# A change to a kernel

A Trainium2 kernel in Tile for eight cores. Each change is traced through the code before it is run; then its result is given, and at the end why.

## The kernel

This version passes the check below.

~~~python
import concourse.bass as bass
import concourse.tile as tile
from concourse import mybir
from concourse.masks import make_identity
from concourse.libnrt import PhysicalAddress, get_dma_mask_from_physical, logical_to_physical_core_id
from concourse.kernels.custom_comms.operand import DstId, remote_transfer
BF = mybir.dt.bfloat16
F32 = mybir.dt.float32
ACT = mybir.ActivationFunctionType
OP = mybir.AluOpType
AX = mybir.AxisListType
EPS = 1e-5
NCOEF = 14
NE = 16
def input_shard_spec():
    return {"x": (("core_a", "core_b", "hbm"), None, None, None)}
def kernel(tc, ins, outs):
    nc = tc.nc
    ins = {k: v[tuple(slice(None) for _ in v.shape)] for k, v in ins.items()}
    x = ins["x"]
    out = outs[0][:, :, :]
    with (
        tc.sbuf_pool(name="sb", bufs=1) as sb,
        tc.psum_pool(name="ps", bufs=1) as ps,
        tc.manual_schedule(engines={mybir.EngineType.PE, mybir.EngineType.Pool}),
    ):
        cnt = [0]
        def S(shape, dt=BF, name=None):
            cnt[0] += 1
            n = name or f"s{cnt[0]}"
            return sb.tile(shape, dt, name=n, tag=n)
        def P(bank, shape, dt=F32):
            cnt[0] += 1
            n = f"p{cnt[0]}"
            return ps.tile(shape, dt, name=n, tag=n, offset=bank * 2048)
        x_sb = S([128, 3, 512], name="x_sb")
        W_sb = S([128, 2, 3, 192], name="W_sb")
        wq_sb = S([96, 2, 768], name="wq_sb")
        wk_sb = S([96, 2, 768], name="wk_sb")
        wv_sb = S([96, 2, 768], name="wv_sb")
        wo_sb = S([128, 6, 192], name="wo_sb")
        gw_sb = S([97, 2, NE], name="gw_sb")
        fc1_sb = S([97, 2, NE, 384], name="fc1_sb")
        fc2_sb = S([128, NE, 3, 192], name="fc2_sb")
        ln_sb = S([32, 384], name="ln_sb")
        bo_sb = S([1, 2, 192], name="bo_sb")
        cs_sb = S([48, 192], name="cs_sb")
        ident = S([128, 128], name="ident")
        make_identity(nc, ident[:])
        xv = x.rearrange("b c (z p) w -> c b z (p w)", p=8)
        nc.sync.dma_start(out=x_sb[:, 0], in_=xv[0])
        nc.scalar.dma_start(out=x_sb[:, 1], in_=xv[1])
        nc.sync.dma_start(out=x_sb[:, 2], in_=xv[2])
        nc.gpsimd.dma_start(out=W_sb[:], in_=ins["L0_tok_W"].rearrange("(u q c) e -> q u c e", u=2, c=3))
        for t, n in ((wq_sb, "q"), (wk_sb, "k"), (wv_sb, "v")):
            nc.sync.dma_start(out=t[:], in_=ins["L0_attn_w_" + n].rearrange("(j p) n -> p j n", j=2))
        nc.gpsimd.dma_start(out=ln_sb[0:16], in_=ins["L0_ffn_ln_w"])
        nc.gpsimd.dma_start(out=ln_sb[16:32], in_=ins["L0_ffn_ln_b"])
        for t in range(2):
            nc.gpsimd.dma_start(out=bo_sb[:, t], in_=ins["L0_attn_b_o"].unsqueeze(0))
        f2v = ins["L0_ffn_fc2_w"].rearrange("e (p k) d -> p e k d", k=3)
        f1v = ins["L0_ffn_fc1_w"].rearrange("e (j p) h -> p j e h", j=2)
        def load2(c):
            es = slice(c * 4, c * 4 + 4)
            nc.sync.dma_start(out=fc2_sb[:, es], in_=f2v[:, es])
        def load1(c):
            es = slice(c * 4, c * 4 + 4)
            for j in range(2):
                nc.sync.dma_start(out=fc1_sb[0:96, j, es], in_=f1v[:, j, es])
        load2(0)
        nc.sync.dma_start(out=wo_sb[:], in_=ins["L0_attn_w_o"].rearrange("(k p) n -> p k n", p=128))
        load2(1)
        load1(0)
        load2(2)
        load1(1)
        load2(3)
        load1(2)
        load1(3)
        ones = S([1, 128], name="ones")
        warm = S([128, 512], name="warm")
        actw = S([128, 1], name="actw")
        mA = S([64, 128], name="mA")
        mB = S([64, 384], name="mB")
        nc.vector.memset(warm[:], 0.0)
        nc.scalar.activation(out=actw[:], in_=warm[:, 0:1], func=ACT.Exp)
        nc.gpsimd.dma_start(out=gw_sb[0:96], in_=ins["L0_ffn_gate_w"].rearrange("(j p) n -> p j n", j=2))
        nc.gpsimd.dma_start(out=gw_sb[96:97, 1], in_=ins["L0_ffn_gate_b"].unsqueeze(0))
        nc.gpsimd.dma_start(out=cs_sb[32:48], in_=ins["L0_ffn_fc2_b"])
        nc.gpsimd.dma_start(out=fc1_sb[96:97, 1], in_=ins["L0_ffn_fc1_b"].unsqueeze(0))
        nc.vector.memset(ones[:], 1.0)
        nc.vector.memset(mA[:], 0.0)
        nc.vector.memset(mB[:], 0.0)
        mAv = mA[:].rearrange("p (a h c) -> p a h c", h=2, c=16)
        mBv = mB[:].rearrange("p (a h c) -> p a h c", h=2, c=16)
        nc.vector.memset(mAv[0:1, :, 0], 1.0)
        nc.vector.memset(mAv[32:33, :, 1], 1.0)
        nc.vector.memset(mBv[0:1, :, 1], -1e30)
        nc.vector.memset(mBv[32:33, :, 0], -1e30)
        every = S([128, 8, 384], name="every")
        nc.vector.memset(every[:], 0.0)
        mhalf = S([128, 2], F32, name="mhalf")
        nc.gpsimd.memset(mhalf[:], -0.5)
        onesq = S([128, 128], name="onesq")
        nc.gpsimd.memset(onesq[:], 1.0)
        lnZ = S([128, 3, 544], name="lnZ")
        nc.gpsimd.memset(lnZ[:], 0.0)
        w2p = S([128, NE, 3, 194], name="w2p")
        nc.gpsimd.memset(w2p[:, :, :, 192:193], 1.0)
        h1T = S([97, 2, 256], name="h1T")
        nc.gpsimd.memset(h1T[96:97, :, :], 1.0)
        ge = S([128, 2, 20], F32, name="ge")
        g3 = S([128, 2, 8], F32, name="g3")
        comb = S([128, 2, NE], F32, name="comb")
        coef = S([128, 2, 48], name="coef")
        for i in range(5):
            nc.gpsimd.memset(ge[:, :, 15 + i:16 + i], -1.0 - i)
            nc.gpsimd.memset(g3[:, :, 3 + i:4 + i], -1.0 - i)
        nc.gpsimd.memset(comb[:, :, 0:1], 1.0)
        nc.gpsimd.memset(coef[:], 0.0)
        def evac(i, out, in_):
            (nc.vector.tensor_copy if i % 2 == 0 else nc.scalar.copy)(out=out, in_=in_)
        def warmup(n, bank):
            pw = P(bank, [128, 512])
            for _ in range(n):
                nc.tensor.matmul(pw[:], warm[:, 0:128], warm[:], start=True, stop=True)
        warmup(5, 7)
        p_h0T = P(3, [96, 2, 256])
        nc.tensor.matmul(
            p_h0T[:].rearrange("p j n -> p (j n)"), warm[:, 0:96], warm[:], start=True, stop=True
        )
        p_sc = [P(4, [128, 2, 512]), P(6, [128, 2, 512])]
        def mask(hf):
            for i in range(2):
                nc.tensor.matmul(p_sc[hf][:, i, 0:192], mA[:], mB[:, 0:192], start=True, stop=True)
        x2 = S([128, 3, 4, 128], name="x2")
        xT = S([128, 3, 2, 256], name="xT")
        pts = []
        for c in range(3):
            pt = P(c, [128, 4, 128], BF)
            pts.append(pt)
            nc.vector.tensor_copy(
                out=x2[:, c].rearrange("k w (p v) -> k w p v", p=8),
                in_=x_sb[:, c, :].rearrange("k (p w v) -> k w p v", p=8, w=4),
            )
            for wx in range(4):
                nc.tensor.transpose(pt[:, wx, :], x2[:, c, wx], ident[:])
            for u in range(2):
                dst = xT[:, c, u].rearrange("q (r w) -> q w r", w=4)
                evac(u + 1, dst, pt[:, :, u::2])
        for c in range(3):
            for u in range(2):
                for j in range(2):
                    i = c * 2 + u
                    nc.tensor.matmul(
                        p_h0T[:, j], W_sb[:, u, c, j * 96:j * 96 + 96], xT[:, c, u],
                        start=False, stop=i == 5, skip_group_check=True,
                    )
        h0T = S([96, 2, 256], name="h0T")
        for j in range(2):
            evac(j, h0T[:, j], p_h0T[:, j])
        mask(0)
        p_ln = P(1, [128, 3, 32], BF)
        for k in range(3):
            nc.tensor.transpose(p_ln[:, k], ln_sb[:, k::3], ident[0:32, 0:32])
        lnT = S([128, 3, 16], F32, name="lnT")
        nc.scalar.copy(out=lnT[:], in_=p_ln[:, :, 0:16])
        nc.scalar.copy(
            out=lnZ[:].rearrange("p k (e s) -> p k e s", s=34)[:, :, :, 0:2],
            in_=p_ln[:].rearrange("p k (w e) -> p k e w", w=2),
        )
        qk = S([128, 6, 2, 256], name="qk")
        def proj_qk(m, bank):
            pq = P(bank, [128, 2, 256])
            for i, w in enumerate((wq_sb, wk_sb)):
                for j in range(2):
                    nc.tensor.matmul(
                        pq[:, i], w[:, j, m * 128:m * 128 + 128], h0T[:, j], start=j == 0, stop=j == 1
                    )
            evac(0 if m in (1, 4) else 1, qk[:, m], pq[:])
        def scores(hf):
            for h in range(hf * 6, hf * 6 + 6):
                for t in range(2):
                    for g in range(4):
                        r = slice((h % 2) * 64, (h % 2) * 64 + 64)
                        cs = slice(t * 128 + g * 32, t * 128 + g * 32 + 32)
                        o = t * 96 + (h // 2 - hf * 3) * 32
                        nc.tensor.matmul(
                            p_sc[hf][g * 32:g * 32 + 32, h % 2, o:o + 32],
                            qk[r, h // 2, 0, cs], qk[r, h // 2, 1, cs],
                            start=False, stop=True, skip_group_check=True,
                        )
        mx = S([128, 2, 2, 6], F32, name="mx")
        sm = S([128, 2, 2, 6], F32, name="sm")
        sd = S([128, 2, 2, 6, 32], F32, name="sd")
        pe_ = S([128, 2, 2, 6, 32], name="pexp")
        pn = S([128, 2, 2, 6, 32], name="pnorm")
        pT = S([128, 2, 2, 6, 32], name="pT")
        def softmax1(hf):
            src = p_sc[hf][:, :, 0:192].rearrange("p i (a k) -> p i a k", k=32)
            nc.vector.tensor_reduce(out=mx[:, hf], in_=src, axis=AX.X, op=OP.max)
            nc.vector.tensor_tensor(
                out=sd[:, hf], in0=src, in1=mx[:, hf].unsqueeze(3).to_broadcast([128, 2, 6, 32]), op=OP.subtract
            )
            nc.scalar.activation(out=pe_[:, hf], in_=sd[:, hf], func=ACT.Exp, scale=0.125)
        def softmax2(hf):
            nc.vector.tensor_reduce(out=sm[:, hf], in_=pe_[:, hf], axis=AX.X, op=OP.add)
            nc.vector.reciprocal(out=sm[:, hf], in_=sm[:, hf])
            eng = nc.gpsimd if hf == 0 else nc.vector
            eng.tensor_tensor(
                out=pn[:, hf], in0=pe_[:, hf], in1=sm[:, hf].unsqueeze(3).to_broadcast([128, 2, 6, 32]), op=OP.mult
            )
        def softmax3(hf):
            nc.vector.transpose(
                out=pT[:, hf].rearrange("p i a b -> p (i a b)"), in_=pn[:, hf].rearrange("p i a b -> p (i a b)")
            )
        v_sb = S([128, 2, 768], name="v_sb")
        def proj_v(t, hf, bank):
            pv = P(bank, [128, 384])
            for j in range(2):
                nc.tensor.matmul(
                    pv[:], h0T[:, j, t * 128:t * 128 + 128], wv_sb[:, j, hf * 384:hf * 384 + 384],
                    start=j == 0, stop=j == 1,
                )
            nc.scalar.copy(out=v_sb[:, t, hf * 384:hf * 384 + 384], in_=pv[:])
        proj_qk(0, 0)
        proj_qk(1, 1)
        proj_qk(2, 2)
        proj_qk(3, 3)
        scores(0)
        softmax1(0)
        mask(1)
        proj_qk(4, 0)
        proj_qk(5, 1)
        proj_v(0, 0, 2)
        scores(1)
        softmax1(1)
        softmax2(0)
        softmax2(1)
        softmax3(0)
        softmax3(1)
        proj_v(1, 0, 0)
        proj_v(0, 1, 1)
        proj_v(1, 1, 0)
        nc.scalar.activation(out=actw[:], in_=pe_[:, 1, 0, 0, 0:1], func=ACT.Gelu)
        p_res = [P(3 - t, [128, 192]) for t in range(2)]
        for t in range(2):
            nc.tensor.matmul(p_res[t][:], ones[:], bo_sb[:, t], start=True, stop=False, skip_group_check=True)
            for i in range(6):
                c, u = divmod(i, 2)
                nc.tensor.matmul(
                    p_res[t][:], xT[:, c, u, t::2], W_sb[:, u, c, :], start=False, stop=False, skip_group_check=True
                )
        def cs_rows(pc, es, first, last):
            for e in es:
                for k in range(3):
                    nc.tensor.matmul(
                        pc[:], lnZ[:, k, e * 32:e * 32 + 32], fc2_sb[:, e, k],
                        start=e == first and k == 0, stop=e == last and k == 2, skip_group_check=True,
                    )
        def prep_w2(e, eng):
            if eng is nc.gpsimd:
                eng.tensor_tensor(
                    out=w2p[:, e, :, 0:192], in0=fc2_sb[:, e],
                    in1=lnT[:, :, e].unsqueeze(2).to_broadcast([128, 3, 192]), op=OP.mult,
                )
            else:
                for k in range(3):
                    eng.tensor_scalar_mul(out=w2p[:, e, k, 0:192], in0=fc2_sb[:, e, k], scalar1=lnT[:, k, e:e + 1])
        p_cs = P(7, [32, 192])
        cs_rows(p_cs, range(0, 6), 0, 11)
        for e in range(4):
            prep_w2(e, nc.gpsimd)
        OT = S([128, 6, 2, 4, 32], name="OT")
        p_o = [P(b, [128, 6, 2, 32]) for b in (0, 1, 4, 5)]
        for hf in range(2):
            for h in range(hf * 6, hf * 6 + 6):
                for t in range(2):
                    for g in range(4):
                        pr = slice(g * 32, g * 32 + 32)
                        nc.tensor.matmul(
                            p_o[g][(h % 2) * 64:(h % 2) * 64 + 64, h // 2, t],
                            v_sb[pr, t, h * 64:h * 64 + 64], pT[pr, hf, h % 2, t * 3 + h // 2 - hf * 3],
                            start=True, stop=True, skip_group_check=True, tile_position=(g * 32, (h % 2) * 64),
                        )
            for g in range(4):
                ks = slice(hf * 3, hf * 3 + 3)
                evac(g, OT[:, ks, :, g, :], p_o[g][:, ks])
        for t in range(2):
            for k in range(6):
                nc.tensor.matmul(
                    p_res[t][:], OT[:, k].rearrange("p a g q -> p (a g q)")[:, t::2], wo_sb[:, k],
                    start=False, stop=k == 5, skip_group_check=True,
                )
        def norm_stats(src, tag):
            st = S([128, 6], F32, name=tag + "st")
            ag = S([128, 2], F32, name=tag + "ag")
            rs = S([128, 1], F32, name=tag + "rs")
            nc.vector.bn_stats(out=st[:], in_=src)
            nc.vector.bn_aggr(out=ag[:], in_=st[:])
            nc.vector.tensor_scalar_add(out=rs[:], in0=ag[:, 1:2], scalar1=EPS)
            nc.gpsimd.tensor_tensor(out=rs[:], in0=rs[:], in1=mhalf[:, 0:1], op=OP.pow)
            return ag, rs
        def norm_apply(out_, src, st):
            nc.vector.tensor_scalar(
                out=out_, in0=src, scalar1=st[0][:, 0:1], scalar2=st[1][:], op0=OP.subtract, op1=OP.mult
            )
        acc = [S([128, 192], F32, name=f"acc{t}") for t in range(2)]
        h1b = S([128, 2, 192], name="h1b")
        cs_rows(p_cs, range(6, 12), 0, 11)
        nc.scalar.copy(out=cs_sb[0:32], in_=p_cs[:])
        st1 = [norm_stats(p_res[t][:], f"l1{t}") for t in range(2)]
        for t in range(2):
            norm_apply(h1b[:, t], p_res[t][:], st1[t])
        p_hT = P(6, [96, 2, 256], BF)
        for t in range(2):
            for j in range(2):
                nc.tensor.transpose(p_hT[:, j, t * 128:t * 128 + 128], h1b[:, t, j * 96:j * 96 + 96], ident[:])
        for j in range(2):
            evac(j, h1T[0:96, j], p_hT[:, j])
        for t in range(2):
            norm_apply(acc[t][:], p_res[t][:], st1[t])
        for e in (4, 5):
            prep_w2(e, nc.vector)
        av = S([128, NE, 2], F32, name="av")
        combr = S([128, NE, 2], F32, name="combr")
        coefm = coef[:, :, 0:32].rearrange("p t (e w) -> p e t w", w=2)
        gts = {}
        pgs = {}
        hb = P(0, [128, 6, 256])
        def fc1(e):
            ph = hb[:, (e % 2) * 3:(e % 2) * 3 + 3]
            for k in range(3):
                for j in range(2):
                    K = 96 + j
                    nc.tensor.matmul(
                        ph[:, k], fc1_sb[0:K, j, e, k::3], h1T[0:K, j], start=j == 0, stop=j == 1
                    )
            gt = sb.tile([128, 3, 256], BF, name="gt", tag="gt", bufs=4)
            nc.scalar.activation(out=gt[:], in_=ph, func=ACT.Gelu)
            g2 = sb.tile([128, 3, 256], BF, name="g2", tag="g2", bufs=4)
            if e % 2 == 0:
                nc.scalar.activation(out=g2[:], in_=gt[:], func=ACT.Square)
            else:
                nc.vector.tensor_tensor(out=g2[:], in0=gt[:], in1=gt[:], op=OP.mult)
            gts[e] = (gt, g2)
        def fc2(e):
            gt, g2 = gts[e]
            pgs[e] = P(4 + e % 4, [128, 2, 256])
            for t in range(2):
                for k in range(3):
                    nc.tensor.matmul(
                        pgs[e][:, t, 0:193], gt[:, k, t * 128:t * 128 + 128], w2p[:, e, k, 0:193],
                        start=k == 0, stop=k == 2, skip_group_check=True,
                    )
        def sumsq(e):
            gt, g2 = gts.pop(e)
            for t in range(2):
                for k in range(3):
                    nc.tensor.matmul(
                        pgs[e][:, t, 193:194], g2[:, k, t * 128:t * 128 + 128], onesq[:, 0:1],
                        start=k == 0, stop=k == 2, skip_group_check=True,
                    )
        def combine(e):
            pg = pgs.pop(e)
            sv = sb.tile([128, 2], F32, name="sv", tag="sv", bufs=3)
            w = sb.tile([128, 2], F32, name="w", tag="w", bufs=3)
            rr = sb.tile([128, 2], F32, name="rr", tag="rr", bufs=3)
            nc.vector.tensor_copy(out=sv[:], in_=pg[:, :, 192])
            nc.vector.scalar_tensor_tensor(
                out=w[:], in0=sv[:], scalar=-1.0 / 384, in1=sv[:], op0=OP.mult, op1=OP.mult
            )
            nc.vector.scalar_tensor_tensor(
                out=w[:], in0=w[:], scalar=384 * EPS, in1=pg[:, :, 193], op0=OP.add, op1=OP.add
            )
            nc.gpsimd.tensor_tensor(out=rr[:], in0=w[:], in1=mhalf[:], op=OP.pow)
            nc.vector.tensor_tensor(out=av[:, e], in0=rr[:], in1=combr[:, e], op=OP.mult)
            for t in range(2):
                nc.vector.scalar_tensor_tensor(
                    out=acc[t][:], in0=pg[:, t, 0:192], scalar=av[:, e, t:t + 1], in1=acc[t][:],
                    op0=OP.mult, op1=OP.add,
                )
            if e < NCOEF:
                nc.vector.scalar_tensor_tensor(
                    out=coefm[:, e, :, 0], in0=sv[:], scalar=-1.0 / 384, in1=av[:, e], op0=OP.mult, op1=OP.mult
                )
        p_g = P(6, [128, 2, 2, 128])
        pgv = [p_g[:, 1, t, 0:NE] for t in range(2)]
        for t in range(2):
            for j in range(2):
                K = 96 + j
                nc.tensor.matmul(
                    pgv[t], h1T[0:K, j, t * 128:t * 128 + 128], gw_sb[0:K, j], start=j == 0, stop=j == 1
                )
        ngm = S([128, 2], F32, name="ngm")
        gs = S([128, 2], F32, name="gs")
        gd = S([128, 2, 15], F32, name="gd")
        gth = S([128, 2, 15], F32, name="gth")
        gdn = S([128, 2, 15], F32, name="gdn")
        g8 = S([128, 2, 8], F32, name="g8")
        gr = S([128, 2, 20], F32, name="gr")
        gsrc = p_g[:, 1, :, 1:16]
        nc.vector.tensor_reduce(out=ngm[:], in_=gsrc, axis=AX.X, op=OP.max)
        nc.vector.tensor_tensor(
            out=gd[:], in0=gsrc, in1=ngm[:].unsqueeze(2).to_broadcast([128, 2, 15]), op=OP.subtract
        )
        nc.scalar.activation(out=gth[:], in_=gd[:], func=ACT.Tanh, scale=0.5)
        nc.vector.tensor_scalar(out=gdn[:], in0=gth[:], scalar1=-1.0, scalar2=1.0, op0=OP.mult, op1=OP.add)
        nc.vector.reciprocal(out=gdn[:], in_=gdn[:])
        nc.vector.scalar_tensor_tensor(
            out=ge[:, :, 0:15], in0=gth[:], scalar=1.0, in1=gdn[:], op0=OP.add, op1=OP.mult
        )
        nc.vector.tensor_reduce(out=gs[:], in_=ge[:, :, 0:15], axis=AX.X, op=OP.add)
        for t in range(2):
            nc.vector.max(out=g8[:, t], in_=ge[:, t, 0:15])
        nc.vector.tensor_copy(out=g3[:, :, 0:3], in_=g8[:, :, 0:3])
        for t in range(2):
            nc.vector.match_replace(out=gr[:, t], in_to_replace=g3[:, t], in_values=ge[:, t], imm_value=0.0)
        nc.vector.tensor_tensor(out=gr[:], in0=ge[:], in1=gr[:], op=OP.subtract)
        nc.vector.reciprocal(out=gs[:], in_=gs[:])
        nc.vector.tensor_tensor(
            out=comb[:, :, 1:16], in0=gr[:, :, 0:15], in1=gs[:].unsqueeze(2).to_broadcast([128, 2, 15]), op=OP.mult
        )
        combT = comb[:].rearrange("p t e -> p e t")
        nc.vector.tensor_scalar_mul(out=combr[:], in0=combT, scalar1=384.0 ** 0.5)
        nc.vector.tensor_copy(out=coefm[:, :, :, 1], in_=combT)
        nc.vector.tensor_copy(out=coef[:, :, 32:48], in_=comb[:])
        fc1(0)
        fc1(1)
        for e in range(NE):
            fc2(e)
            if e + 2 < NE:
                fc1(e + 2)
            sumsq(e)
            combine(e)
            if e + 6 < NE:
                prep_w2(e + 6, nc.vector if e % 3 == 2 else nc.gpsimd)
            if e == 4:
                p_c2 = P(3, [32, 192])
                cs_rows(p_c2, range(12, 16), 12, 15)
                nc.vector.tensor_tensor(out=cs_sb[0:32], in0=cs_sb[0:32], in1=p_c2[:], op=OP.add)
            if e in (10, 11):
                ce = e + 4
                p_mu = P(3, [128, 192])
                for k in range(3):
                    nc.tensor.matmul(p_mu[:], onesq[:], w2p[:, ce, k, 0:192], start=k == 0, stop=k == 2)
                nc.vector.scalar_tensor_tensor(
                    out=w2p[:, ce, :, 0:192], in0=p_mu[:].unsqueeze(1).to_broadcast([128, 3, 192]),
                    scalar=-1.0 / 384, in1=w2p[:, ce, :, 0:192], op0=OP.mult, op1=OP.add,
                )
            if e == NE - 2:
                p_fT = P(3, [48, 2, 128], BF)
                cT = S([48, 2, 128], name="cT")
                for t in range(2):
                    nc.tensor.transpose(p_fT[:, t], coef[:, t], ident[:])
                nc.scalar.copy(out=cT[:], in_=p_fT[:])
                p_f = [P(4 + t, [128, 192]) for t in range(2)]
                for t in range(2):
                    nc.tensor.matmul(p_f[t][:], cT[:, t], cs_sb[:], start=True, stop=True)
                    nc.vector.tensor_tensor(out=acc[t][:], in0=acc[t][:], in1=p_f[t][:], op=OP.add)
        fin = S([128, 2, 192], name="fin")
        st2 = [norm_stats(acc[t][:], f"l2{t}") for t in range(2)]
        for t in range(2):
            norm_apply(fin[:, t], acc[t][:], st2[t])
        fflat = fin[:].rearrange("p t d -> p (t d)")
        ov = out.rearrange("(r z) n d -> r (z n d)", r=8).rearrange("r (p f) -> p r f", p=128)
        with tc.collective(replica_groups=[list(range(8))], shared_outs=[every[:]], sems=1) as cc:
            for arm in tc.SwitchCoreId([mybir.EngineType.Pool], n=512):
                rank = arm.logical % 8
                base = arm.logical - rank
                n4 = arm.node_id_4
                phys = [logical_to_physical_core_id((base + r) % 128, n4, trn_type="TRN2") for r in range(8)]
                if rank:
                    pa = PhysicalAddress.from_phys(phys[0])
                    cc.remote_dma(
                        every[:, rank], fflat, remote_sem=cc.sems[0], pid=pa.pnc, routing_id=pa.rid,
                        dma_engine_mask=get_dma_mask_from_physical(phys[rank], phys[0]),
                    )
                else:
                    cc.wait_entry_barrier(synchronizes=[every[:]])
                    n = sum(bin(get_dma_mask_from_physical(p, phys[0])).count("1") for p in phys[1:])
                    cc.wait_inc(cc.sems[0], n, acquire=[every[:]])
        nc.sync.dma_start(out=ov[:, 0], in_=fflat)
        nc.sync.dma_start(out=ov[:, 1:4], in_=every[:, 1:4])
        nc.scalar.dma_start(out=ov[:, 4:8], in_=every[:, 4:8])
~~~

## The check

Each version is built for the chip and then run in the instruction-level simulator with its race detector on. The run must end, and the outputs must be finite and agree with the reference within bounds. A version can fail by a data race, a semaphore race, a deadlock, NaN or inf, wrong values, a read of memory that it has not written, or a refusal by the build. The simulator fills memory that was never written with NaN and refuses most reads of bytes that still belong to an earlier tile. Tile gives a tile its slot at its first write; tiles of one tag take their slots in the order in which the code first writes them, while other ready work may be reordered; a deadlock over slots is found when the kernel is built.

## Change 1, to the kernel above

~~~diff
--- before.py
+++ after.py
@@ -22,7 +22,7 @@
     with (
         tc.sbuf_pool(name="sb", bufs=1) as sb,
         tc.psum_pool(name="ps", bufs=1) as ps,
-        tc.manual_schedule(engines={mybir.EngineType.PE, mybir.EngineType.Pool}),
+        tc.manual_schedule(engines={mybir.EngineType.PE, mybir.EngineType.Pool, mybir.EngineType.DVE, mybir.EngineType.Activation}),
     ):
         cnt = [0]
         def S(shape, dt=BF, name=None):
@@ -46,12 +46,12 @@
         bo_sb = S([1, 2, 192], name="bo_sb")
         cs_sb = S([48, 192], name="cs_sb")
         ident = S([128, 128], name="ident")
-        make_identity(nc, ident[:])
         xv = x.rearrange("b c (z p) w -> c b z (p w)", p=8)
         nc.sync.dma_start(out=x_sb[:, 0], in_=xv[0])
         nc.scalar.dma_start(out=x_sb[:, 1], in_=xv[1])
-        nc.sync.dma_start(out=x_sb[:, 2], in_=xv[2])
-        nc.gpsimd.dma_start(out=W_sb[:], in_=ins["L0_tok_W"].rearrange("(u q c) e -> q u c e", u=2, c=3))
+        nc.gpsimd.dma_start(out=x_sb[:, 2], in_=xv[2])
+        make_identity(nc, ident[:])
+        nc.sync.dma_start(out=W_sb[:], in_=ins["L0_tok_W"].rearrange("(u q c) e -> q u c e", u=2, c=3))
         for t, n in ((wq_sb, "q"), (wk_sb, "k"), (wv_sb, "v")):
             nc.sync.dma_start(out=t[:], in_=ins["L0_attn_w_" + n].rearrange("(j p) n -> p j n", j=2))
         nc.gpsimd.dma_start(out=ln_sb[0:16], in_=ins["L0_ffn_ln_w"])
@@ -134,19 +134,23 @@
                 nc.tensor.matmul(p_sc[hf][:, i, 0:192], mA[:], mB[:, 0:192], start=True, stop=True)
         x2 = S([128, 3, 4, 128], name="x2")
         xT = S([128, 3, 2, 256], name="xT")
-        pts = []
-        for c in range(3):
-            pt = P(c, [128, 4, 128], BF)
-            pts.append(pt)
+        def relayout(c):
             nc.vector.tensor_copy(
                 out=x2[:, c].rearrange("k w (p v) -> k w p v", p=8),
                 in_=x_sb[:, c, :].rearrange("k (p w v) -> k w p v", p=8, w=4),
             )
+        def patch_t(c):
+            pt = P(c, [128, 4, 128], BF)
             for wx in range(4):
                 nc.tensor.transpose(pt[:, wx, :], x2[:, c, wx], ident[:])
             for u in range(2):
-                dst = xT[:, c, u].rearrange("q (r w) -> q w r", w=4)
-                evac(u + 1, dst, pt[:, :, u::2])
+                evac(u, xT[:, c, u].rearrange("q (r w) -> q w r", w=4), pt[:, :, u::2])
+        relayout(0)
+        relayout(1)
+        patch_t(0)
+        relayout(2)
+        patch_t(1)
+        patch_t(2)
         for c in range(3):
             for u in range(2):
                 for j in range(2):
@@ -159,15 +163,6 @@
         for j in range(2):
             evac(j, h0T[:, j], p_h0T[:, j])
         mask(0)
-        p_ln = P(1, [128, 3, 32], BF)
-        for k in range(3):
-            nc.tensor.transpose(p_ln[:, k], ln_sb[:, k::3], ident[0:32, 0:32])
-        lnT = S([128, 3, 16], F32, name="lnT")
-        nc.scalar.copy(out=lnT[:], in_=p_ln[:, :, 0:16])
-        nc.scalar.copy(
-            out=lnZ[:].rearrange("p k (e s) -> p k e s", s=34)[:, :, :, 0:2],
-            in_=p_ln[:].rearrange("p k (w e) -> p k e w", w=2),
-        )
         qk = S([128, 6, 2, 256], name="qk")
         def proj_qk(m, bank):
             pq = P(bank, [128, 2, 256])
@@ -176,7 +171,7 @@
                     nc.tensor.matmul(
                         pq[:, i], w[:, j, m * 128:m * 128 + 128], h0T[:, j], start=j == 0, stop=j == 1
                     )
-            evac(0 if m in (1, 4) else 1, qk[:, m], pq[:])
+            evac(0 if m == 1 else 1, qk[:, m], pq[:])
         def scores(hf):
             for h in range(hf * 6, hf * 6 + 6):
                 for t in range(2):
@@ -195,21 +190,20 @@
         pe_ = S([128, 2, 2, 6, 32], name="pexp")
         pn = S([128, 2, 2, 6, 32], name="pnorm")
         pT = S([128, 2, 2, 6, 32], name="pT")
-        def softmax1(hf):
+        def bc(a):
+            return a.unsqueeze(3).to_broadcast([128, 2, 6, 32])
+        def sm_max(hf):
             src = p_sc[hf][:, :, 0:192].rearrange("p i (a k) -> p i a k", k=32)
             nc.vector.tensor_reduce(out=mx[:, hf], in_=src, axis=AX.X, op=OP.max)
-            nc.vector.tensor_tensor(
-                out=sd[:, hf], in0=src, in1=mx[:, hf].unsqueeze(3).to_broadcast([128, 2, 6, 32]), op=OP.subtract
-            )
+            nc.vector.tensor_tensor(out=sd[:, hf], in0=src, in1=bc(mx[:, hf]), op=OP.subtract)
+        def sm_exp(hf):
             nc.scalar.activation(out=pe_[:, hf], in_=sd[:, hf], func=ACT.Exp, scale=0.125)
-        def softmax2(hf):
+        def sm_sum(hf):
             nc.vector.tensor_reduce(out=sm[:, hf], in_=pe_[:, hf], axis=AX.X, op=OP.add)
             nc.vector.reciprocal(out=sm[:, hf], in_=sm[:, hf])
-            eng = nc.gpsimd if hf == 0 else nc.vector
-            eng.tensor_tensor(
-                out=pn[:, hf], in0=pe_[:, hf], in1=sm[:, hf].unsqueeze(3).to_broadcast([128, 2, 6, 32]), op=OP.mult
-            )
-        def softmax3(hf):
+        def sm_mul(hf, eng):
+            eng.tensor_tensor(out=pn[:, hf], in0=pe_[:, hf], in1=bc(sm[:, hf]), op=OP.mult)
+        def sm_t(hf):
             nc.vector.transpose(
                 out=pT[:, hf].rearrange("p i a b -> p (i a b)"), in_=pn[:, hf].rearrange("p i a b -> p (i a b)")
             )
@@ -227,20 +221,33 @@
         proj_qk(2, 2)
         proj_qk(3, 3)
         scores(0)
-        softmax1(0)
         mask(1)
+        sm_max(0)
         proj_qk(4, 0)
         proj_qk(5, 1)
+        sm_exp(0)
         proj_v(0, 0, 2)
         scores(1)
-        softmax1(1)
-        softmax2(0)
-        softmax2(1)
-        softmax3(0)
-        softmax3(1)
-        proj_v(1, 0, 0)
-        proj_v(0, 1, 1)
+        sm_max(1)
+        p_ln = P(3, [128, 3, 32], BF)
+        for k in range(3):
+            nc.tensor.transpose(p_ln[:, k], ln_sb[:, k::3], ident[0:32, 0:32])
+        lnT = S([128, 3, 16], F32, name="lnT")
+        nc.scalar.copy(out=lnT[:], in_=p_ln[:, :, 0:16])
+        nc.scalar.copy(
+            out=lnZ[:].rearrange("p k (e s) -> p k e s", s=34)[:, :, :, 0:2],
+            in_=p_ln[:].rearrange("p k (w e) -> p k e w", w=2),
+        )
+        proj_v(1, 0, 4)
+        sm_exp(1)
+        proj_v(0, 1, 5)
         proj_v(1, 1, 0)
+        sm_sum(0)
+        sm_mul(0, nc.gpsimd)
+        sm_sum(1)
+        sm_mul(1, nc.vector)
+        sm_t(0)
+        sm_t(1)
         nc.scalar.activation(out=actw[:], in_=pe_[:, 1, 0, 0, 0:1], func=ACT.Gelu)
         p_res = [P(3 - t, [128, 192]) for t in range(2)]
         for t in range(2):
@@ -270,6 +277,7 @@
         cs_rows(p_cs, range(0, 6), 0, 11)
         for e in range(4):
             prep_w2(e, nc.gpsimd)
+        prep_w2(4, nc.vector)
         OT = S([128, 6, 2, 4, 32], name="OT")
         p_o = [P(b, [128, 6, 2, 32]) for b in (0, 1, 4, 5)]
         for hf in range(2):
@@ -297,8 +305,9 @@
             rs = S([128, 1], F32, name=tag + "rs")
             nc.vector.bn_stats(out=st[:], in_=src)
             nc.vector.bn_aggr(out=ag[:], in_=st[:])
-            nc.vector.tensor_scalar_add(out=rs[:], in0=ag[:, 1:2], scalar1=EPS)
-            nc.gpsimd.tensor_tensor(out=rs[:], in0=rs[:], in1=mhalf[:, 0:1], op=OP.pow)
+            nc.gpsimd.tensor_scalar(
+                out=rs[:], in0=ag[:, 1:2], scalar1=EPS, scalar2=-0.5, op0=OP.add, op1=OP.pow
+            )
             return ag, rs
         def norm_apply(out_, src, st):
             nc.vector.tensor_scalar(
@@ -317,10 +326,7 @@
                 nc.tensor.transpose(p_hT[:, j, t * 128:t * 128 + 128], h1b[:, t, j * 96:j * 96 + 96], ident[:])
         for j in range(2):
             evac(j, h1T[0:96, j], p_hT[:, j])
-        for t in range(2):
-            norm_apply(acc[t][:], p_res[t][:], st1[t])
-        for e in (4, 5):
-            prep_w2(e, nc.vector)
+        prep_w2(5, nc.gpsimd)
         av = S([128, NE, 2], F32, name="av")
         combr = S([128, NE, 2], F32, name="combr")
         coefm = coef[:, :, 0:32].rearrange("p t (e w) -> p e t w", w=2)
@@ -340,9 +346,10 @@
             g2 = sb.tile([128, 3, 256], BF, name="g2", tag="g2", bufs=4)
             if e % 2 == 0:
                 nc.scalar.activation(out=g2[:], in_=gt[:], func=ACT.Square)
-            else:
-                nc.vector.tensor_tensor(out=g2[:], in0=gt[:], in1=gt[:], op=OP.mult)
             gts[e] = (gt, g2)
+        def square(e):
+            gt, g2 = gts[e]
+            nc.vector.tensor_tensor(out=g2[:], in0=gt[:], in1=gt[:], op=OP.mult)
         def fc2(e):
             gt, g2 = gts[e]
             pgs[e] = P(4 + e % 4, [128, 2, 256])
@@ -360,8 +367,9 @@
                         pgs[e][:, t, 193:194], g2[:, k, t * 128:t * 128 + 128], onesq[:, 0:1],
                         start=k == 0, stop=k == 2, skip_group_check=True,
                     )
-        def combine(e):
-            pg = pgs.pop(e)
+        sts = {}
+        def stat(e):
+            pg = pgs[e]
             sv = sb.tile([128, 2], F32, name="sv", tag="sv", bufs=3)
             w = sb.tile([128, 2], F32, name="w", tag="w", bufs=3)
             rr = sb.tile([128, 2], F32, name="rr", tag="rr", bufs=3)
@@ -373,6 +381,10 @@
                 out=w[:], in0=w[:], scalar=384 * EPS, in1=pg[:, :, 193], op0=OP.add, op1=OP.add
             )
             nc.gpsimd.tensor_tensor(out=rr[:], in0=w[:], in1=mhalf[:], op=OP.pow)
+            sts[e] = (sv, rr)
+        def combine(e):
+            pg = pgs.pop(e)
+            sv, rr = sts.pop(e)
             nc.vector.tensor_tensor(out=av[:, e], in0=rr[:], in1=combr[:, e], op=OP.mult)
             for t in range(2):
                 nc.vector.scalar_tensor_tensor(
@@ -404,6 +416,8 @@
             out=gd[:], in0=gsrc, in1=ngm[:].unsqueeze(2).to_broadcast([128, 2, 15]), op=OP.subtract
         )
         nc.scalar.activation(out=gth[:], in_=gd[:], func=ACT.Tanh, scale=0.5)
+        for t in range(2):
+            norm_apply(acc[t][:], p_res[t][:], st1[t])
         nc.vector.tensor_scalar(out=gdn[:], in0=gth[:], scalar1=-1.0, scalar2=1.0, op0=OP.mult, op1=OP.add)
         nc.vector.reciprocal(out=gdn[:], in_=gdn[:])
         nc.vector.scalar_tensor_tensor(
@@ -431,9 +445,15 @@
             if e + 2 < NE:
                 fc1(e + 2)
             sumsq(e)
-            combine(e)
-            if e + 6 < NE:
-                prep_w2(e + 6, nc.vector if e % 3 == 2 else nc.gpsimd)
+            if e:
+                combine(e - 1)
+            if e % 2 == 0:
+                square(e + 1)
+            if e + 6 < NE and e % 3 == 2:
+                prep_w2(e + 6, nc.vector)
+            stat(e)
+            if e + 6 < NE and e % 3 != 2:
+                prep_w2(e + 6, nc.gpsimd)
             if e == 4:
                 p_c2 = P(3, [32, 192])
                 cs_rows(p_c2, range(12, 16), 12, 15)
@@ -447,7 +467,7 @@
                     out=w2p[:, ce, :, 0:192], in0=p_mu[:].unsqueeze(1).to_broadcast([128, 3, 192]),
                     scalar=-1.0 / 384, in1=w2p[:, ce, :, 0:192], op0=OP.mult, op1=OP.add,
                 )
-            if e == NE - 2:
+            if e == NE - 1:
                 p_fT = P(3, [48, 2, 128], BF)
                 cT = S([48, 2, 128], name="cT")
                 for t in range(2):
@@ -457,6 +477,7 @@
                 for t in range(2):
                     nc.tensor.matmul(p_f[t][:], cT[:, t], cs_sb[:], start=True, stop=True)
                     nc.vector.tensor_tensor(out=acc[t][:], in0=acc[t][:], in1=p_f[t][:], op=OP.add)
+        combine(NE - 1)
         fin = S([128, 2, 192], name="fin")
         st2 = [norm_stats(acc[t][:], f"l2{t}") for t in range(2)]
         for t in range(2):
~~~

### Trace

1. Hunks in order.
 - `manual_schedule` also names DVE and Activation.
 - `make_identity` follows the x loads; `x_sb[:, 2]` moves to the gpsimd queue and `W_sb` to sync.
 - `relayout`/`patch_t` are split (banks 0 to 2, `x2`, `xT`).
 - The `p_ln`/`lnT`/`lnZ` block moves later, from bank 1 to bank 3.
 - `qk` evacuation of m=4 goes to ACT.
 - softmax is split into five helpers; `mask(1)` is hoisted; `proj_v` uses banks 2, 4, 5, 0.
 - `prep_w2(4)` moves earlier; `prep_w2(5)` goes to Pool.
 - `norm_stats` uses one Pool `tensor_scalar`.
 - The `acc` initialisation moves into the gate code.
 - Odd squares are deferred into `square`; `combine` is split into `stat`/`combine`, one trip late.
 - The `p_fT` block moves from e=14 to e=15, and `combine(15)` follows the loop.

2. Four in-order engines. The question is whether some instruction now waits on one printed later. Data dependences point to earlier code. A slot wait can point forward only if a tile is first written before an older tile in that slot has had its last access. So the banks and tags need a walk in code order.

3. Loads. `W_sb` now comes over HWDGE, which cannot cast. `W_sb` is bf16; `x_sb`, `wq_sb` and `fc1_sb` are also bf16 and already load through `nc.sync`, so the input set looks bf16, though the dtype of `L0_tok_W` itself is not printed. In "(u q c) e -> q u c e", c and e are adjacent in the source, so the pattern is 128 x 2 x 576 contiguous elements. Legal, and few descriptors. `x_sb[:, 2]` over SWDGE uses the same `xv[2]` view, last dim contiguous. `ident` is first read by `patch_t(0)`, after its writer.

4. Patches. `relayout(0)`, `relayout(1)`, `patch_t(0)`, `relayout(2)`, `patch_t(1)`, `patch_t(2)`: each `x2[:, c]` is written before its transposes. `evac(u, ...)` sends u=0 to DVE and u=1 to ACT; together they write both halves of `xT[:, c]`. Both read one bank, which Tile serializes as a same-bank pair. The accumulation into `p_h0T` comes after all three patches.

5. Banks through attention:
 - Bank 0: pt0, qk0, qk4, `proj_v(1,1,0)`, p_o[0].
 - Bank 1: pt1, qk1, qk5, p_o[1].
 - Bank 2: pt2, qk2, `proj_v(0,0,2)`, p_res[1].
 - Bank 3: p_h0T, qk3, p_ln, p_res[0].
 - Banks 4-5: p_sc[0], then `proj_v(1,0,4)` and `proj_v(0,1,5)`, then p_o[2], p_o[3].
 - Banks 6-7: warmup in 7, p_sc[1], then p_cs in 7 and p_hT in 6.

 Is p_sc[0] still read when `proj_v(1,0,4)` starts? Its only readers are the reduce and subtract in `sm_max(0)`, printed before `proj_qk(4, 0)`. `sm_exp` reads `sd` in SBUF. So its release lies earlier on DVE. For p_sc[1], `sm_max(1)` precedes `cs_rows(p_cs, ...)`. p_ln is read by two ACT copies before `p_res[0]` is first written. No forward wait.

6. Masks. `mask(1)` writes with start=True over all 128 partitions and columns 0:192 of banks 6 and 7, setting the bits. `scores(1)` then adds with start=False, and no start=True reaches those banks between them. The Trainium skill, on PSUM, says a flagless write adds where the bit is set; that holds here.

7. Moved `lnT`/`lnZ`. Who reads them first? `cs_rows(p_cs, range(0, 6), ...)` reads `lnZ` and `prep_w2(0)` reads `lnT`; both are printed below the moved block. The Pool memset of `lnZ` is much earlier. `prep_w2(4, nc.vector)` is also below, and its other input `fc2_sb[:, 4]` comes from `load2(1)`, a sync DMA that waits on no DVE work.

8. Softmax order. `sm_exp(0)` and `sm_exp(1)` precede `sm_sum`; `sm_mul(0, nc.gpsimd)` touches only SBUF; `sm_t` follows both multiplies. `pe_[:, 1, 0, 0, 0:1]` is written before the Gelu table warm-up reads it.

9. `norm_stats`. Pool `tensor_scalar` takes `ag[:, 1:2]` in fp32 SBUF and computes (v+EPS)^-0.5 from immediates. `pow` is already run on Pool through `tensor_tensor`, and PSUM is not touched. `rs` is written whole, so the lost DVE add leaves no unwritten byte. The Trainium skill does not say which op pairs this form takes.

10. `acc` initialisation. It reads p_res[0] (bank 3) and p_res[1] (bank 2), while `hb = P(0, [128, 6, 256])` covers 6144 bytes, banks 0 to 2. Could `hb` claim bank 2 too early? Its first write is in `fc1(0)`, printed after the gate code and hence after both `norm_apply(acc[t][:], ...)`. Bank 3 is next used by p_c2 at e=4. `p_g` in bank 6 only needs p_hT evacuated, which is done. The first `combine` is at e=1, after `acc` exists.

11. `g2`, four slots. First writes run 0, 2, 1, 4, 3, 6, 5, ... because odd squares come late. At e=0, `fc1(2)` writes g2(2), `sumsq(0)` reads g2(0), and `square(1)` takes a third slot. At e=2, g2(4) takes the fourth; `square(3)` needs g2(0)'s slot, last read at e=0. At e=4, g2(6) and g2(5) take the slots of g2(1) and g2(2), read at e=1 and e=2. At e=14, `square(15)` precedes `sumsq(15)`, and `gts[15]` exists from e=13. Every wait points back.

12. `gt`: gt(4) at e=2 reuses gt(0), read by `fc2(0)` and its Square. gt(5) at e=3 reuses gt(1), whose late reader `square(1)` ran at e=0 and whose `fc2(1)` ran at e=1. `sv`, `w`, `rr` have three slots: `stat(e)` makes one after `combine(e-1)` has spent the previous `sv` and `rr`, so the extra lifetime fits.

13. `pgs`. Bank 4+e%4: pg(4) at e=4 needs pg(0), finished by `combine(0)` at e=1. pg(15) is in bank 7. At e=15, p_f takes banks 4 and 5, which held pg(12) and pg(13), combined at e=13 and e=14. pg(15) is left alone for the trailing `combine(15)`.

14. Coefficients. The transpose at e=15 needs `coefm` for e<14; `combine(13)` ran at e=14. Experts 14 and 15 use the centred `w2p` from e=10 and 11: `prep_w2(14)` (e=8) and `prep_w2(15)` (e=9) precede it. `acc` receives p_f, then `combine(15)`, then the stats. The sum is complete.

15. `prep_w2` coverage: 0-3, 4, 5, then e+6 for e=0..9, split by e%3==2, gives 6..15 once each, each before its `fc2`.

16. Weighing. No slot wait points forward and no read precedes its writer. The riskiest accesses are the reuse of banks 4 and 5 by `proj_v`, closed by `sm_max(0)` being printed earlier, and the out-of-order `g2` writes, closed by step 11. What remains is builder acceptance of the moved DMAs and the Pool `tensor_scalar`. The forecast is a pass.

Verdict before the run: it passes the check (chance of passing: 86 in 100).

### Result

The version was refused by the build.

~~~text
AssertionError: tensor_scalar on nc.gpsimd: op0=add and op1=pow must each be one of bypass, add, subtract, mult, max, min, is_equal, is_gt, is_ge, is_le, is_lt, the Pool engine's TENSOR_SCALAR op set (neuron-cc: NCC_IXCG966 "Instruction engine check failed (Pool)"; a bit-vector op pair is a Vector-engine-only form there, NCC_IBIR766). not_equal and the bit-vector ops run on nc.vector.tensor_scalar; divide, pow, mod and abs_max on neither engine's tensor_scalar
~~~

## Trying a fix

The message refuses a `tensor_scalar` on `nc.gpsimd` whose pair is op0=add and op1=pow: Pool's set for that form has add but no pow, and the message adds that pow is in neither engine's `tensor_scalar`. The change set it off in `norm_stats`, where `nc.gpsimd.tensor_scalar(... scalar1=EPS, scalar2=-0.5, op0=OP.add, op1=OP.pow)` replaced an add on DVE and a Pool `tensor_tensor` with `pow`. Step 9 took the accepted `tensor_tensor` pow as cover for the other form. It is the only printed `tensor_scalar` with `pow`; `stat` keeps `tensor_tensor` with `mhalf`. A repair can add EPS in an allowed form and raise to -0.5 through `tensor_tensor`. Moving the line to DVE would be refused too. Keeping both operations on Pool preserves the aim of freeing DVE of the add: `tensor_scalar` with add and a bypassing second op is not needed, since `tensor_scalar_add` does it.

~~~diff
--- before.py
+++ after.py
@@ -306,7 +306,6 @@
             nc.vector.bn_stats(out=st[:], in_=src)
             nc.vector.bn_aggr(out=ag[:], in_=st[:])
-            nc.gpsimd.tensor_scalar(
-                out=rs[:], in0=ag[:, 1:2], scalar1=EPS, scalar2=-0.5, op0=OP.add, op1=OP.pow
-            )
+            nc.gpsimd.tensor_scalar_add(out=rs[:], in0=ag[:, 1:2], scalar1=EPS)
+            nc.gpsimd.tensor_tensor(out=rs[:], in0=rs[:], in1=mhalf[:, 0:1], op=OP.pow)
             return ag, rs
         def norm_apply(out_, src, st):
~~~

The add is in the set that the message lists for Pool, and the pow returns to the form and operands that the passing kernel used. `mhalf` is filled early, and Tile adds the wait between the two instructions on `rs`, so the in-place pair is ordered. The build stopped at the first refusal, so a later fault, such as the `W_sb` load on sync or a slot wait in the loop, may still be hidden. The slot walk makes that unlikely. Chance of passing: 85 in 100.

The patched version passed the check.

The run confirms that the refused form was the only thing in this version that the check objected to; the patched version was not run on a chip. The patch cures the fault for the check: a legal add and a `tensor_tensor` power compute the same formula. It gives up the folding into one Pool instruction and keeps the add off DVE. The other hunks passed together, and none was tested alone.

## Why change 1 failed

The build decides this case by the op set of the instruction form, a rule that comes from the message: both ops of a Pool `tensor_scalar` have to be in that form's own set. Schedule, slots and data play no part. Before the change, `norm_stats` was safe because its `pow` stood in a Pool `tensor_tensor`, with the exponent read from `mhalf`, and EPS was added by a separate instruction.

On a chip. The build refuses this version, so no program exists and nothing reaches a chip.

The trace in hindsight. Step 9 went wrong. From "`pow` is already run on Pool through `tensor_tensor`" it carried the permission over to another instruction, left the op pair open and still closed. Step 16 named builder acceptance of this instruction as a remaining doubt, yet forecast a pass.

The printed code held a hint. In the kernel before the change, all Pool powers use `tensor_tensor` with a tile `mhalf` that is filled with -0.5 only for that purpose, and the old `norm_stats` spent a separate add first. With immediates legal for `pow`, that tile would be needless. This is a strong sign, not proof; the op set itself is in the message.

Steps 5, 10, 11 and 13, on banks and slots, and step 14, on the coefficients, hold. The patched version keeps the change's order and passed, which fits them.

To carry over. When a change fuses ALU ops into one `tensor_scalar`, check each op against the op set of that instruction on its engine; `pow` being accepted in Pool `tensor_tensor` does not make it legal in a `tensor_scalar`, where the message allows it on neither engine.
